# Attention, normalisation and a group-routed mixture of experts over 2048 tokens

A Trainium2 kernel in raw Bass, and a series of changes to it. Each change is traced through the code, then its result is given.

The kernel projects queries, keys and values, stores bf16 splits of queries and keys in DRAM scratch, and reloads them as row tensors into three slots. For eight groups of four heads, PE writes the scores for the maxima into banks 5 to 7, scores into banks 0 to 3 and attention values into bank 4; DVE reduces the maxima, ACT takes exponentials and Pool masks the diagonal blocks. The issue orders of PE, ACT and Pool come from a small schedule model, `attention_order`. A tail then transposes, projects and normalises the result, routes the tokens, and runs 17 up and down units for each of four token chunks. Every dependence between engines is an explicit counting semaphore.

## The inputs

The reference program's inputs, by name, type and shape:

~~~text
L0_attn_x: float32 [2, 1024, 128]
L0_attn_Wq: float32 [128, 128]
L0_attn_bq: float32 [128]
L0_attn_Wk: float32 [128, 128]
L0_attn_bk: float32 [128]
L0_attn_Wv: float32 [128, 128]
L0_attn_bv: float32 [128]
L0_attn_Wo: float32 [128, 128]
L0_attn_bo: float32 [128]
L0_attn_attn_scale: float32 [1]
L0_ffn_gate_weight: float32 [32, 128]
L0_ffn_e_score_correction_bias: float32 [32]
L0_ffn_experts_gate_up: float32 [32, 128, 128]
L0_ffn_experts_down: float32 [32, 128, 64]
L0_ffn_shared_gate_w: float32 [128, 128]
L0_ffn_shared_up_w: float32 [128, 128]
L0_ffn_shared_down_w: float32 [128, 128]
~~~

## The kernel

This version passes the check below. Parts that the changes do not touch are left out, as marked.

~~~python
import concourse.bass as bass
from concourse import mybir
from concourse.alu_op_type import AluOpType as ALU
from contextlib import ExitStack
P = 128
B, T, C = 2, 1024, 128
HEADS, D = 16, 8
CHUNK = 64
E, I, TOP_K = 32, 64, 6
N_GROUP, TOPK_GROUP = 8, 4
ROUTE_SCALE = 2.5
EPS = 1e-5
BANK = 512
NTOK = B * T
NT = NTOK // P
NC = NTOK // BANK
KT = T // P
HG = 4
GPB = HEADS // HG
NG = B * GPB
STRIP = P // HG
NS = 3
NPAIR = E // 2
WIDE_G = N_GROUP + 8 - TOPK_GROUP
WIDE_E = E + 8 - TOP_K
NU = NPAIR + 1
ROWS_QK = 48
HALF_ROWS = 64
K_EXP = ROWS_QK + 3
PER_HALF = HG // 2
ONES = float.fromhex("0x1.007f000000000p+0")
PART_QT = ((3, 2, 1, 0), (6, 5, 4))
PART_KEYS = HG * KT // 2
# ... lines 34 to 47 left out
def max_entries():
    entries, waiting = [], []
    for g in range(NG):
        for part in range(2):
            units = [("unit", g, part, cells, half_) for cells in max_cells(part) for half_ in range(2)]
            entries += units[0:TOP_AFTER] + waiting + units[TOP_AFTER:]
            waiting = [("top", g, part, None, None)]
    return entries + waiting
TOP_AFTER = 4
MAX_RING = 3
ENTRIES = max_entries()
NM = sum(2 * len(max_cells(part)) for part in range(2))
READS_THROUGH, TOPS_THROUGH = ([sum(e[0] == kind for e in ENTRIES[:k + 1]) for k in range(len(ENTRIES))]
                               for kind in ("unit", "top"))
FIRST_OF = {e[1]: k for k, e in reversed(list(enumerate(ENTRIES))) if e[0] == "unit"}
TOP_ENTRY = {(e[1], e[2]): k for k, e in enumerate(ENTRIES) if e[0] == "top"}
PART_STARTS = {next(k for k, e in enumerate(ENTRIES) if e[:3] == ("unit", g, part)) for g in range(NG) for part in range(2)}
LAST_OF = {(e[1], e[2]): k for k, e in enumerate(ENTRIES) if e[0] == "unit"}
def blocks():
    lower = [kt for pair in zip(range(KT - 1, KT // 2 - 1, -1), range(KT // 2 - 1, -1, -1)) for kt in pair]
    return [(kt, 0) for kt in lower] + [(kt, 1) for kt in range(KT - 1, KT // 2 - 1, -1)]
BLOCKS = blocks()
NB = len(BLOCKS)
LOWER = KT
QCOLS = [P * (kt + 1) - BANK if h else min(BANK, P * (kt + 1)) for kt, h in BLOCKS]
DIAGONAL = [kt // (KT // 2) == h for kt, h in BLOCKS]
NDIAG = sum(DIAGONAL)
DIAG_BEFORE = [sum(DIAGONAL[:c]) for c in range(NB)]
SLOTS = 4
def exp_units():
    return [(c, js) for c, m in enumerate(QCOLS) for js in (((0, 1),) if 2 * m <= BANK else ((0,), (1,)))]
EXPU = exp_units()
NE = len(EXPU)
EXPS_UP_TO = [sum(u[0] <= c for u in EXPU) for c in range(NB)]
PROJ_BANK = 6
TAIL_BANKS = (6, 7, 5, 4)
RAW_SLOTS = 6
QUAD = 4
CB = 4
FIRST_TAIL = ([("out", 0, t) for t in range(QUAD)] + [("turn", 0, 0), ("proj", 0, 0)]
              + [("out", 1, t) for t in range(QUAD)] + [("turn", 1, 0), ("x1T", 0, 0), ("logit", 0, 0), ("proj", 1, 0),
                                                        ("comb", 0, 0), ("x1T", 1, 0)])
LATE_AT = {2: (0, "logit", 1, 0), 6: (1, "out", 0, 0), 7: (1, "out", 0, 1), 8: (1, "out", 0, 2), 10: (1, "out", 0, 3),
           11: (0, "comb", 1, 0), 12: (1, "turn", 0, 0), 13: (1, "proj", 0, 0), 19: (1, "x1T", 0, 0),
           20: (1, "out", 1, 0), 21: (1, "logit", 0, 0), 22: (1, "out", 1, 1), 25: (1, "out", 1, 2),
           27: (1, "out", 1, 3), 29: (1, "turn", 1, 0), 30: (1, "proj", 1, 0), 31: (1, "comb", 0, 0),
           36: (1, "x1T", 1, 0), 38: (1, "logit", 1, 0), 47: (1, "comb", 1, 0)}
NORM_AT = {15: 2, 32: 3}
ROUTER_AT = {4: 1, 23: 2, 40: 3}
SLICES = ((0,), (1, 2), (3,), (4,), (5,), (6,), (7,))
PLACE = {(0, *step): (k % 2, k // 2 + 1) for k, step in enumerate(FIRST_TAIL)}
PLACE.update({step: (2 + n % 2, n // 2 + 1) for n, step in enumerate(LATE_AT.values())})
LAST = -3e38
BIAS_BEHIND = ((0, 0), (0, 2), (1, 1), (2, 1))
POOL_RANK = {"first": 0, "split": 1, "values": 2, "bias": 2, "unit": 3, "mask": 4}
BETWEEN_MASKS = [c for c in range(LOWER) if DIAGONAL[c]][:3]
def attention_order():
    ev = [(g, n) for g in range(NG) for n in range(NE)]
    mm = [(0, k) for k in range(len(ENTRIES))]
    vv = [(g, n) for g in range(NG) for n in range(NB)]
    hop, rows_latency, load = 240, 6500, 7500
    LEAD = 1.5
    t = act = dve = pool = tail_ready = 0.0
# ... lines 111 to 118 left out
    def run_act(until):
        nonlocal act, pool
        while act_todo:
            what, g, n, ready, cost = min(act_todo, key=lambda a: max(a[3], act))
            start = max(ready, act)
            if start > until:
                return
            act_todo.remove((what, g, n, ready, cost))
            act = start + cost
            act_order.append((what, g, n))
# ... lines 129 to 135 left out
    def run_pool(until):
        nonlocal pool
        while pool_todo:
            task = min(pool_todo, key=lambda a: (max(a[3], pool), POOL_RANK[a[0]]))
            what, g, n, ready, cost = task
            if max(ready, pool) > until:
                return
            pool_todo.remove(task)
            pool = max(ready, pool) + cost
            pool_order.append((what, g, n))
            if what == "split":
                top_done[g, n] = pool + hop
            elif what == "mask":
                masked[g, n] = pool + hop
                k = BETWEEN_MASKS.index(n) if n in BETWEEN_MASKS else -1
                if k == 1 and g + 1 < NG:
                    pool_todo.append(("values", g + 1, 0, pool, 750))
                if (g, k) in BIAS_BEHIND:
# ... lines 154 to 156 left out
    def ready_e():
        k = i["e"]
        g, n = ev[k]
        c = EXPU[n][0]
        out = max(top_done.get((g, BLOCKS[c][1]), 1e18) + rows_latency, x_done.get(ev[k - 2], 1e18) if k >= 2 else 0)
        last = NB * g + c - SLOTS
        if last >= 0:
            out = max(out, v_done.get((last // NB, last % NB), 1e18) - 300)
        return out
    def ready_m():
        k = i["m"]
        kind, g, part, _, _ = ENTRIES[k]
        if k / (NM + 2) - i["e"] / NE > LEAD and i["e"] < len(ev):
            return 1e18
        out = m_done.get(k - MAX_RING, 0)
        if kind == "top":
            out = max(out, joined.get(g, 1e18) if part == 0 else m_done[LAST_OF[g, part]] + hop)
        if g >= NS:
            out = max(out, e_done.get((g - NS, NE - 1), 1e18) + load)
        return out
    def ready_v():
        g, c = vv[i["v"]]
        out = x_done.get((g, EXPS_UP_TO[c] - 1), 1e18)
        if DIAGONAL[c]:
            out = max(out, masked.get((g, c), 1e18))
        if c == 0:
            out = max(out, copied.get((g - 1, 1), 1e18))
        elif c == LOWER:
            out = max(out, copied.get((g, 0), 1e18))
        return out
    def ready_t():
        return tail_ready if i["m"] == len(mm) else 1e18
    while any(i[k] < len(s) for k, s in streams.items()):
        run_act(t)
        run_pool(t)
        ready = [(f(), rank, k) for rank, (k, f, s) in enumerate(
            (("t", ready_t, tt), ("m", ready_m, mm), ("e", ready_e, ev), ("v", ready_v, vv))) if i[k] < len(s)]
        now = [c for c in ready if c[0] <= t]
        others = [max(a[3], act) for a in act_todo] + [max(a[3], pool) for a in pool_todo]
        if not now and others and min(c[0] for c in ready) > min(others):
            run_act(min(others))
            run_pool(min(others))
            continue
        when, _, k = min(now, key=lambda c: c[1]) if now else min(ready)
        t = max(t, when)
        if k == "e":
# ... lines 203 to 224 left out
        elif k == "t":
            kind, q, _ = FIRST_TAIL[i[k]]
            if kind == "x1T":
                masks_before.append(sum(x_done.get((g, EXPS_UP_TO[c] - 1), 1e18) <= x1_ready - 2700
                                        for g in range(NG) for c in range(NB) if DIAGONAL[c]))
            t += {"proj": 900, "logit": 400, "comb": 250}.get(kind, 250)
            tail_ready = t + lag[kind]
# ... lines 232 to 257 left out
def build(nc, a, out):
    f32, bf16, f32r = mybir.dt.float32, mybir.dt.bfloat16, mybir.dt.float32r
    ACT, AX = mybir.ActivationFunctionType, mybir.AxisListType
    ctx = ExitStack()
    with ctx:
        def sb(name, shape, dt):
            return ctx.enter_context(nc.sbuf_tensor(name, shape, dt))
        def sem(name):
            return ctx.enter_context(nc.semaphore(name))
# ... lines 267 to 277 left out
        w_down = sb("w_down", [P, NU, P], f32)
        x = sb("x", [P, NT, C], f32)
        Vg = sb("Vg", [P, 2, KT, HG, STRIP], f32)
        rows_q = sb("rows_q", [P, NS, PER_HALF * T], bf16)
# ... lines 282 to 287 left out
        mn = sb("mn", [PART_KEYS, 2, P], f32)
        oT = sb("oT", [P, NG, T], f32)
        rec = sb("rec", [P, 2, HEADS], f32)
        stats = sb("stats", [P, NT, 6], f32)
        mv = sb("mv", [P, NT, 2], f32)
        ve, half, rstd = (sb(n, [P, NT], f32) for n in ("ve", "half", "rstd"))
        csum, cs2 = sb("csum", [P, KT], f32), sb("cs2", [P, KT], f32)
        with ExitStack() as early:
            def first(name, shape, dt):
                return early.enter_context(nc.sbuf_tensor(name, shape, dt))
            xT, V = first("xT", [P, NTOK], f32), first("V", [P, NT, C], f32)
            wq, wk, wv, bvr = (first(n, [P, C], f32) for n in ("wq", "wk", "wv", "bvr"))
            first("filler", [P, 4 * C], f32)
# ... lines 301 to 313 left out
        def piece_of(n):
            at[0] += n
            return work[:, at[0] - n:at[0]]
# ... lines 317 to 322 left out
        ps = ctx.enter_context(nc.psum_tensor("ps", [P, 8 * BANK], f32))
        def bank(n, cols=BANK, at=0):
            return ps[:, n * BANK + at:n * BANK + at + cols]
        wq_loaded = sem("wq_loaded")
        proj_loaded = sem("proj_loaded")
        xT_loaded = [sem(f"xT_loaded_{n}") for n in range(NC)]
        wv_loaded = sem("wv_loaded")
        mask_consts_loaded = sem("mask_consts_loaded")
        v_consts_loaded = sem("v_consts_loaded")
# ... lines 332 to 338 left out
        split_steps = sem("split_steps")
        parts_ready = sem("parts_ready")
        parts_stored = [sem("parts_stored_0"), sem("parts_stored_1")]
        v_projected = sem("v_projected")
        v_ready = sem("v_ready")
        slot0_cleared = sem("slot0_cleared")
        slots_cleared = sem("slots_cleared")
        rows_loaded = [sem(f"rows_loaded_{n}") for n in range(NS)]
        max_rows_loaded = [[sem(f"max_rows_loaded_{part}_{n}") for n in range(NS)] for part in range(2)]
        max_scores = sem("max_scores")
# ... lines 349 to 393 left out
        def pairs(i):
            return i - (i + NU - 1) // NU
        def wait_read(eng, i):
            if i % NU:
                eng.wait_ge(gated_ready, pairs(i + 1))
            else:
                eng.wait_ge(hidden_ready, i + 1)
        MAX_BANK = 5
        VALUES = 4
        def max_bank(k):
            return MAX_BANK + k % MAX_RING
        def maxima_of(plane):
            of = mx[:, plane * PART_KEYS:(plane + 1) * PART_KEYS]
            return of, of.rearrange("p (j q) -> p j q", q=KT // 2)
        def wait_max_bank(pe, k):
            if ENTRIES[k][0] == "unit":
                pe.wait_ge(max_read, READS_THROUGH[k])
            else:
                pe.wait_ge(tops_copied, TOPS_THROUGH[k])
        ACC, BACK = 6, 7
        BACK_AT = {48: 0, 53: 1, 58: 2}
        SUM_AT = {at + 2: n for at, n in BACK_AT.items()}
        STORE_AT = {at + 9: n for at, n in SUM_AT.items() if n < NC - 2}
        ROOTS = ((2, 2 * QUAD), (3, 3 * QUAD), *((4 + n, QUAD * n) for n in range(NC)))
        def place(step):
            which, count = PLACE[step]
            return tail_read[which], count, bank(TAIL_BANKS[which])
        def wait_step(eng, step):
            read, count, _ = place(step)
            eng.wait_ge(read, count)
        def load_row_tensor(eng, g, which):
            b, r = g // GPB, slice((g % GPB) * STRIP, (g % GPB + 1) * STRIP)
            s, dst = g % NS, (rows_q, rows_k)[which]
            for half_ in range(2):
# ... lines 428 to 435 left out
                for row, n, src in spans:
                    eng.dma_start(dst[at + row:at + row + n, s, :], src).then_inc(rows_loaded[s], 16)
        ROWS_ALL = 12 * 16
        MAX_ROWS_ALL = 2 * 16
# ... lines 440 to 442 left out
        def _(sp):
            def load_chunk(n):
                sp.dma_start(xT[:, n * BANK:(n + 1) * BANK],
                             a["xT"][:, n * BANK:(n + 1) * BANK]).then_inc(xT_loaded[n], 16)
# ... lines 447 to 451 left out
            sp.dma_start(bk[:, :], a["bk"]).then_inc(proj_loaded, 16)
            sp.dma_start(wv[:, :], a["wvT"]).then_inc(wv_loaded, 16)
            for n in range(1, NC):
                load_chunk(n)
# ... lines 456 to 461 left out
            def load_rows(g):
                if g == GPB:
                    sp.wait_ge(parts_stored[1], 16 * NC)
                load_row_tensor(sp, g, 0)
                load_row_tensor(sp, g, 1)
            def store_parts(n):
                q_or_k, n4 = n % 2, n // 2
                sp.wait_ge(parts_ready, n + 1)
                half_batch = slice((n4 % 2) * BANK, (n4 % 2 + 1) * BANK)
                sp.dma_start(scr[q_or_k, n4 // 2][:, :, half_batch].rearrange("h c t -> c h t"),
                             parts[:, n, :, :]).then_inc(parts_stored[n4 // 2], 16)
# ... lines 473 to 476 left out
            load_row_tensor(sp, 0, 0)
            sp.wait_ge(rows_loaded[0], ROWS_ALL)
            for n in range(NC, 2 * NC):
                store_parts(n)
# ... lines 481 to 487 left out
            def load_unit(u):
                if u >= RAW_SLOTS:
                    sp.wait_ge(unit_split_steps, 2 * (u - RAW_SLOTS + 1))
                sp.dma_start(w_raw[:, u % RAW_SLOTS, :],
                             a["unitT"][:, u, 0:2 * P]).then_inc(unit_loaded[u % RAW_SLOTS], 16)
# ... lines 493 to 505 left out
            def store_output(n):
                sp.wait_ge(y_ready, QUAD * (n + 1))
                sp.dma_start(out[n * BANK:(n + 1) * BANK, :].rearrange("(t p) c -> p t c", p=P),
                             yy[:, n % 2, :, :]).then_inc(out_stored[n % 2], 16)
            u = 0
            for g in range(NG):
# ... lines 512 to 517 left out
                if 1 <= g <= NG - NS:
                    sp.wait_ge(exp_scores, NE * g)
                    load_rows(g + NS - 1)
                for _ in range(3):
                    if u < NU:
                        load_unit(u)
                        u += 1
            sp.wait_ge(exp_scores, NE * (NG - 2))
            for n in range(NC):
                sp.wait_ge(comb_stored[n], 16)
# ... lines 528 to 543 left out
        def _(pool):
# ... lines 545 to 553 left out
            def values(g):
                pool.wait_ge(v_consts_loaded, 16 * 2)
                pool.wait_ge(v_ready, 2 * (g // GPB + 1))
                if g >= 2:
                    pool.wait_ge(values_used, NB * (g - 1))
                c0 = (g % GPB) * STRIP
                src = V[:, (g // GPB) * KT:(g // GPB + 1) * KT, c0:c0 + STRIP]
                bias = bvr[:, c0:c0 + STRIP].rearrange("p (j d) -> p j d", d=D)
                pool.tensor_tensor(Vg[:, g % 2, :, :, 0:D], src.rearrange("p k (j d) -> p k j d", d=D),
                                   bias.unsqueeze(1).to_broadcast([P, KT, HG, D]), ALU.add).then_inc(values_ready, 1)
                pool.wait_ge(values_ready, g + 1)
            def mask(g, c):
                pool.wait_ge(exps_ready, NE * g + EXPS_UP_TO[c])
                at = QCOLS[c] - P
                v = probs[:, c % SLOTS, :, :]
# ... lines 569 to 577 left out
            def split_unit(u):
                pool.wait_ge(unit_loaded[u % RAW_SLOTS], 16 * (u // RAW_SLOTS + 1))
                pool.tensor_copy(w_hi[:, u, :], w_raw[:, u % RAW_SLOTS, :]).then_inc(unit_split_steps, 1)
                pool.wait_ge(unit_split_steps, 2 * u + 1)
                pool.tensor_tensor(w_lo[:, u, :], w_raw[:, u % RAW_SLOTS, :], w_hi[:, u, :],
                                   ALU.subtract).then_inc(unit_split_steps, 1)
                pool.wait_ge(unit_split_steps, 2 * u + 2)
            def root(n, at, k):
                pool.wait_ge(var_ready, n + 1)
                pool.tensor_tensor(rstd[:, at:at + k], ve[:, at:at + k], half[:, at:at + k],
                                   ALU.pow).then_inc(rstd_ready, 1)
                pool.wait_ge(rstd_ready, n + 1)
# ... lines 590 to 602 left out
            def begin():
                values(0)
            def bias(n):
                pool.wait_ge(tail_consts_loaded, 16 * 5)
                quad = x[:, QUAD * n:QUAD * (n + 1), :]
                pool.tensor_tensor(quad, quad, bob[:, :].unsqueeze(1).to_broadcast([P, QUAD, C]),
                                   ALU.add).then_inc(x_biased, 1)
                pool.wait_ge(x_biased, n + 1)
# ... lines 611 to 631 left out
        def _(act):
# ... lines 633 to 635 left out
            for n in range(2 * NC):
                act.wait_ge(proj_done, n + 1)
                if n >= 2:
                    act.wait_ge(parts_ready, n - 1)
                how = dict(scale=scale[:, 0:1], bias=bqs[:, 0:1]) if n % 2 == 0 else dict(bias=bk[:, 0:1])
                act.activation(q32[:, n % 2, :], bank(PROJ_BANK + n % 2), ACT.Identity, **how).then_inc(proj_copied, 1)
                act.activation(parts[:, n, 0, :], bank(PROJ_BANK + n % 2), ACT.Identity, **how).then_inc(proj_copied, 1)
            act.wait_ge(parts_stored[0], 16 * NC)
            act.wait_ge(slot0_cleared, 2)
            load_row_tensor(act, 0, 1)
            for n in range(NC):
                act.wait_ge(v_projected, n + 1)
                act.copy(V[:, 4 * n:4 * n + 4, :], bank(n).rearrange("p (t c) -> p t c", c=C)).then_inc(v_ready, 1)
            def exponentials(g, n):
                c, js = EXPU[n]
                cols, per = QCOLS[c], len(js)
                act.wait_ge(exp_scores, NE * g + n + 1)
                if NB * g + c >= SLOTS:
                    act.wait_ge(values_used, NB * g + c - SLOTS + 1)
# ... lines 655 to 658 left out
                else:
                    src, dst = src[:, :, 0:cols], dst[:, :, js[0], :]
                act.activation(dst, src, ACT.Exp).then_inc(exps_ready, 1)
            def copy_top(g, part):
                k = TOP_ENTRY[g, part]
                if g >= 1:
                    act.wait_ge(max_split, 2 * g + part - 1)
                act.wait_ge(tops_ready, 2 * g + part + 1)
                act.activation(mn[:, part, :], bank(max_bank(k), P)[0:PART_KEYS, :], ACT.Copy,
                               scale=-1.0).then_inc(tops_copied, 1)
            def copy_output(g, h):
                act.wait_ge(values_used, NB * g + (NB if h else LOWER))
                act.copy(oT[:, g, h * BANK:(h + 1) * BANK], bank(VALUES)).then_inc(output_copied[h], 1)
            def tail_step(step):
                b, kind, q, _ = step
                n, (o, count, src) = 2 * b + q, place(step)
                if kind == "turn":
                    act.wait_ge(out_by_channel, n + 1)
                    act.copy(attT[:, :], src).then_inc(o, 1)
                elif kind == "x1T":
                    act.wait_ge(x1_by_channel, n + 1)
                    if n == 0:
                        act.wait_ge(values_ready, NG)
                    act.copy(x1hi[:, n * BANK:(n + 1) * BANK], src).then_inc(x1_high, 1)
                elif kind == "logit":
                    act.wait_ge(logits_ready, n + 1)
                    if b:
                        act.wait_ge(comb_ready, q + 1)
                    act.activation(ex[:, q * QUAD * E:(q + 1) * QUAD * E], src[:, 0:QUAD * E], ACT.Exp,
                                   scale=-1.0).then_inc(o, 1)
                elif kind == "comb":
                    act.wait_ge(comb_by_expert, n + 1)
                    cols = slice(n * BANK, (n + 1) * BANK)
                    act.copy(combT[:, cols], src[0:E, :]).then_inc(o, 1)
                    act.wait_ge(o, count)
                    act.dma_start(a["weights"][:, cols], combT[:, cols]).then_inc(comb_stored[n], 16)
            def gate(i):
                act.wait_ge(gates_ready, i + 1)
                if i >= 2:
                    wait_read(act, i - 2)
                act.activation(sg[:, i % 2, :], bank(i % 2), ACT.Silu).then_inc(silu_ready, 1)
            for kind, g, n in act_order:
                if kind == "x":
# ... lines 702 to 711 left out
            def expert_sum(n):
                act.wait_ge(down_done, NU * (n + 1))
                if n >= 2:
                    act.wait_ge(sum_by_token, n - 1)
                act.copy(moT[:, n % 2, :], bank(ACC)).then_inc(sum_copied, 1)
            for i in range(NC * NU + 1):
                if i >= NU and i % NU == 2:
# ... lines 719 to 725 left out
        def _(dve):
            for at in (HALF_ROWS // 2, 3 * HALF_ROWS // 2):
                dve.memset(rows_k[at:at + HALF_ROWS // 2, 0, :].bitcast(f32), ONES).then_inc(slot0_cleared, 1)
            for n in range(2 * NC):
# ... lines 730 to 735 left out
                dve.tensor_tensor(parts[:, n, 2, :], r32[:, s, :], parts[:, n, 1, :],
                                  ALU.subtract).then_inc(parts_ready, 1)
            def reduce(k):
                _, g, part, cells, half_ = ENTRIES[k]
                (j, qt, _, m, _, first), per = cells[0], len(cells)
                j += half_ * PER_HALF
                if g >= 1 and k in PART_STARTS:
                    dve.wait_ge(tops_ready, TOPS_THROUGH[k] if part else 2 * g - 1)
                dve.wait_ge(max_scores, READS_THROUGH[k])
                src = bank(max_bank(k), per * m).rearrange("p (j m) -> p j m", j=per)
                if per == 4:
                    at = PART_KEYS + KT // 2 * j + qt % (KT // 2)
                    src = src.rearrange("p (b j) m -> p b j m", b=2)
                    dst = mx[:, at:at + 2 * PART_KEYS].rearrange("p (b n) -> p b n", b=2)[:, :, 0:KT:KT // 2]
                else:
                    dst = maxima_of(part if first else 2)[1][:, j:j + per, qt % (KT // 2)]
                dve.tensor_reduce(dst, src, AX.X, ALU.max).then_inc(max_read, 1)
                if part == 1 and k == LAST_OF[g, 0] + 1:
                    dve.wait_ge(max_read, READS_THROUGH[k - 1])
# ... lines 755 to 765 left out
            def steps_before(n):
                steps[0] += n
                return steps[0] - n
# ... lines 769 to 782 left out
            def residual(step):
                n, (done, _, src) = 2 * step[0] + step[2], place(step)
                dve.wait_ge(projected, n + 1)
                quad = x[:, QUAD * n:QUAD * (n + 1), :]
                dve.tensor_tensor(quad, src.rearrange("p (t c) -> p t c", c=C), quad, ALU.add).then_inc(done, 1)
            def statistics(step):
                n = 2 * step[0] + step[2]
                wait_step(dve, step)
                for t in range(QUAD * n, QUAD * (n + 1)):
                    dve.bn_stats(stats[:, t, :], x[:, t, :]).then_inc(stats_ready, 1)
            def aggregate(n, before):
                dve.wait_ge(stats_ready, before + QUAD)
                for t in range(QUAD * n, QUAD * (n + 1)):
                    dve.bn_aggr(mv[:, t, :], stats[:, t, :]).then_inc(moments_ready, 1)
                dve.wait_ge(moments_ready, before + QUAD)
                quad = slice(QUAD * n, QUAD * (n + 1))
                dve.tensor_scalar(ve[:, quad], mv[:, quad, 1], EPS, None, ALU.add).then_inc(var_ready, 1)
            def first_norm(n, before):
                dve.wait_ge(rstd_ready, before + 1)
                for t in range(QUAD * n, QUAD * (n + 1)):
                    dve.tensor_scalar(x[:, t, :], x[:, t, :], mv[:, t, 0:1], rstd[:, t:t + 1],
                                      ALU.subtract, ALU.mult).then_inc(x1_normed, 1)
            def x1_low(step):
                n, (done, _, src) = 2 * step[0] + step[2], place(step)
                dve.wait_ge(x1_high, n + 1)
                cols = slice(n * BANK, (n + 1) * BANK)
                dve.tensor_tensor(x1lo[:, cols], src, x1hi[:, cols], ALU.subtract).then_inc(done, 1)
# ... lines 810 to 913 left out
            def second_sum(n):
                dve.wait_ge(sum_by_token, n + 1)
                if n >= 2:
                    dve.wait_ge(out_stored[n % 2], 16 * (n // 2))
                dve.tensor_tensor(yy[:, n % 2, :, :], bank(BACK).rearrange("p (t c) -> p t c", c=C),
                                  x[:, QUAD * n:QUAD * (n + 1), :], ALU.add).then_inc(y_summed, 1)
            def second_norm(n, step):
# ... lines 921 to 934 left out
            for i in range(NC * NU):
# ... lines 936 to 940 left out
                dve.wait_ge(silu_ready, i + 1)
                dve.wait_ge(ups_ready, i + 1)
                if i >= 2:
                    dve.wait_ge(down_done, i - 1)
                if u:
                    dve.tensor_tensor(au[:, i % 2, :], bank(2 + i % 2), sg[:, i % 2, :],
                                      ALU.mult).then_inc(gated_ready, 1)
                    dve.wait_ge(gated_ready, pairs(i + 1))
# ... lines 949 to 952 left out
                else:
                    dve.tensor_tensor(hh[:, i % 2, :], bank(2 + i % 2), sg[:, i % 2, :],
                                      ALU.mult).then_inc(hidden_ready, 1)
                if i == 1:
                    x1_low((0, "x1T", 1, 0))
            dve.wait_ge(sum_by_token, NC)
            for t in range(QUAD):
                dve.bn_stats(stats[:, NT - QUAD + t, :], bank(BACK, P, t * P)).then_inc(stats_ready, 1)
            aggregate(NC - 1, QUAD * (4 + NC - 1))
            dve.wait_ge(out_stored[(NC - 1) % 2], 16 * ((NC - 1) // 2))
            dve.wait_ge(rstd_ready, 4 + NC)
            for t in range(NT - QUAD, NT):
                dve.tensor_scalar(yy[:, (NC - 1) % 2, t % QUAD, :], bank(BACK, P, t % QUAD * P), mv[:, t, 0:1],
                                  rstd[:, t:t + 1], ALU.subtract, ALU.mult).then_inc(y_ready, 1)
        @block.tensor
        def _(pe):
            def project_values(t):
                n = t // QUAD
                mm = pe.matmul(bank(n, P, t % QUAD * P), xT[:, t * P:(t + 1) * P], wv[:, :], start=True, stop=True)
                if t % QUAD == QUAD - 1:
                    mm.then_inc(v_projected, 1)
            pe.wait_ge(wq_loaded, 16)
            for n in range(2 * NC):
                if n == 1:
                    pe.wait_ge(proj_loaded, 64)
                if n % 2 == 0:
                    pe.wait_ge(xT_loaded[n // 2], 16)
                if n >= 2:
                    pe.wait_ge(proj_copied, 2 * (n - 1))
                n4 = n // 2
                pe.matmul(bank(PROJ_BANK + n % 2), (wq, wk)[n % 2][:, :], xT[:, n4 * BANK:(n4 + 1) * BANK],
                          start=True, stop=True).then_inc(proj_done, 1)
                if n == 1:
                    pe.wait_ge(wv_loaded, 16)
                if n >= 1:
                    project_values(2 * n - 2)
                    project_values(2 * n - 1)
            project_values(NT - 2)
            project_values(NT - 1)
            def max_entry(k):
                kind, g, part, cells, half_ = ENTRIES[k]
                s = g % NS
                if k >= MAX_RING:
                    wait_max_bank(pe, k - MAX_RING)
                if kind == "top":
                    if g == 0:
                        pe.wait_ge(v_consts_loaded, 16 * 2)
                    if part == 0:
                        pe.wait_ge(max_joined, g + 1)
                    else:
                        pe.wait_ge(max_read, READS_THROUGH[LAST_OF[g, part]])
                    pe.transpose(bank(max_bank(k), P)[0:PART_KEYS, :], maxima_of(part)[0],
                                 ident[:, :]).then_inc(tops_ready, 1)
                    return
                if k == FIRST_OF[g]:
                    pe.wait_ge(rows_loaded[s], ROWS_ALL * (g // NS + 1))
                    if g == 0:
                        pe.wait_ge(mask_consts_loaded, 16 * 4)
                        pe.wait_ge(proj_copied, 4 * NC)
                r0 = half_ * HALF_ROWS
                for j, qt, k0, m, at, first in cells:
                    q = rows_q[r0:r0 + ROWS_QK, s, j * T + qt * P:j * T + (qt + 1) * P]
                    mm = pe.matmul(bank(max_bank(k), m, at), q,
                                   rows_k[r0:r0 + ROWS_QK, s, j * T + k0:j * T + k0 + m],
                                   start=True, stop=not first, tile_position=(r0, 0))
                    for piece, cols in ((0, CHUNK), (1, P)) if first else ():
                        mm = pe.matmul(bank(max_bank(k), cols, at), ident_of[piece][r0:r0 + HALF_ROWS, :],
                                       mask_of[piece][r0:r0 + HALF_ROWS, 0:cols], start=False, stop=piece == 1,
                                       tile_position=(r0, 0))
                mm.then_inc(max_scores, 1)
            def exp_unit(g, n):
# ... lines 1024 to 1028 left out
                if g == 0 and n < 2:
                    pe.wait_ge(v_ready, 2 * n + 2)
                if NE * g + n >= 2:
                    pe.wait_ge(exps_ready, NE * g + n - 1)
                for a_, j in enumerate(js):
                    for half_ in range(2):
                        r = slice(half_ * HALF_ROWS, half_ * HALF_ROWS + K_EXP)
                        q0 = j * T + upper * BANK
                        mm = pe.matmul(bank((n % 2) * 2 + half_, cols, a_ * cols),
                                       rows_k[r, s, j * T + kt * P:j * T + (kt + 1) * P],
                                       rows_q[r, s, q0:q0 + cols],
                                       start=True, stop=True, tile_position=(half_ * HALF_ROWS, 0))
                mm.then_inc(exp_scores, 1)
            def values(g, c):
                (kt, upper), cols = BLOCKS[c], QCOLS[c]
                if c == 0:
                    pe.wait_ge(values_ready, g + 1)
                    if g >= 1:
                        pe.wait_ge(output_copied[1], g)
                elif c == LOWER:
                    pe.wait_ge(output_copied[0], g + 1)
                pe.wait_ge(exps_ready, NE * g + EXPS_UP_TO[c])
                if DIAGONAL[c]:
                    pe.wait_ge(squares_masked, 2 * (NDIAG * g + DIAG_BEFORE[c] + 1))
                for j in range(HG):
                    mm = pe.matmul(bank(VALUES, cols)[STRIP * j:STRIP * (j + 1), :],
                                   Vg[:, g % 2, kt, j, :], probs[:, c % SLOTS, j, 0:cols],
                                   start=c in (0, LOWER), stop=c in (LOWER - 1, NB - 1),
                                   tile_position=(0, STRIP * j), skip_group_check=True)
                mm.then_inc(values_used, 1)
            def tail_step(step):
                b, kind, q, i = step
                n, (done, count, dst) = 2 * b + q, place(step)
                if count > 1:
                    pe.wait_ge(done, count - 1)
                elif b == 0 and kind == "out":
                    pe.wait_ge(max_read, NM * NG)
                    pe.wait_ge(tops_copied, 2 * NG)
                else:
                    pe.wait_ge(output_copied[1], NG)
                if kind == "out":
                    if q == 0 and i == 0:
                        for h in range(2):
                            pe.wait_ge(output_copied[h], GPB * (b + 1))
                    t = QUAD * q + i
                    for g in range(GPB):
                        mm = pe.transpose(dst[:, g * P:(g + 1) * P], oT[:, b * GPB + g, t * P:(t + 1) * P],
                                          ident[:, :])
                    mm.then_inc(out_by_token, 1)
                elif kind == "turn":
                    wait_step(pe, (b, "out", q, QUAD - 1))
                    wait_step(pe, (b, "out", q, QUAD - 2))
                    for t in range(QUAD):
                        mm = pe.transpose(dst[:, t * P:(t + 1) * P], att[:, t * C:(t + 1) * C], ident[:, :])
                    mm.then_inc(out_by_channel, 1)
                elif kind == "proj":
                    wait_step(pe, (b, "turn", q, 0))
                    for t in range(QUAD):
                        mm = pe.matmul(dst[:, t * P:(t + 1) * P], attT[:, t * P:(t + 1) * P], wo[:, :],
                                       start=True, stop=True)
                    mm.then_inc(projected, 1)
                elif kind == "x1T":
                    pe.wait_ge(x1_normed, QUAD * (n + 1))
                    for t in range(QUAD):
                        mm = pe.transpose(dst[:, t * P:(t + 1) * P], x[:, QUAD * n + t, :], ident[:, :])
                    mm.then_inc(x1_by_channel, 1)
                elif kind == "logit":
                    wait_step(pe, (b, "x1T", q, 0))
                    pe.wait_ge(gate_split, 2)
                    for t in range(QUAD):
                        cols = slice((QUAD * n + t) * P, (QUAD * n + t + 1) * P)
                        o = dst[:, t * E:(t + 1) * E]
                        pe.matmul(o, x1hi[:, cols], gate_hi[:, :], start=True, stop=False)
                        pe.matmul(o, x1hi[:, cols], gate_lo[:, :], start=False, stop=False)
                        mm = pe.matmul(o, x1lo[:, cols], gate_hi[:, :], start=False, stop=True)
                    mm.then_inc(logits_ready, 1)
                else:
                    pe.wait_ge(comb_ready, n + 1)
                    for t in range(QUAD):
                        mm = pe.transpose(dst[0:E, t * P:(t + 1) * P], comb3[:, QUAD * q + t, :], ident[:, :])
                    mm.then_inc(comb_by_expert, 1)
            def up(i, halves=(0, 1)):
                n, u = i // NU, i % NU
                cols = slice(n * BANK, (n + 1) * BANK)
                for half_ in halves:
                    dst, ready = ((bank(i % 2), gates_ready), (bank(2 + i % 2), ups_ready))[half_]
                    if i >= 2 and half_ == 0:
                        pe.wait_ge(silu_ready, i - 1)
                    if i >= 2 and half_ == 1:
                        wait_read(pe, i - 2)
                    w = slice(half_ * P, (half_ + 1) * P)
                    pe.matmul(dst, w_hi[:, u, w], x1hi[:, cols], start=True, stop=False)
                    pe.matmul(dst, w_hi[:, u, w], x1lo[:, cols], start=False, stop=False)
                    pe.matmul(dst, w_lo[:, u, w], x1hi[:, cols], start=False, stop=True).then_inc(ready, 1)
            for kind, g, n in pe_order:
                if kind == "e":
                    exp_unit(g, n)
                elif kind == "m":
                    max_entry(n)
                elif kind == "v":
                    i = n - (NB - 3)
                    if g == NG - 1 and i in (0, 1):
                        if i == 0:
                            pe.wait_ge(unit_split_steps, 2 * NU)
                            pe.wait_ge(exps_ready, NE * NG - 1)
                            up(0, (0,))
                            up(1, (0,))
                            pe.wait_ge(exps_ready, NE * NG)
                        up(i, (1,))
                    values(g, n)
                else:
                    tail_step((0, *FIRST_TAIL[n]))
            def down(i):
                n, u = i // NU, i % NU
                if i == 0:
                    pe.wait_ge(downs_loaded, 16)
                    wait_step(pe, (0, "comb", 0, 0))
                pe.wait_ge(hidden_ready, i + 1)
                if u == 0 and n >= 1:
                    pe.wait_ge(sum_copied, n)
                pe.matmul(bank(ACC), w_down[:, u, :], hh[:, i % 2, :], start=u == 0,
                          stop=u == NU - 1).then_inc(down_done, 1)
            def back(n):
                pe.wait_ge(sum_copied, n + 1)
                if n == 0:
                    wait_step(pe, (0, "x1T", 1, 0))
                else:
                    pe.wait_ge(y_summed, n)
                for t in range(QUAD):
                    mm = pe.transpose(bank(BACK, P, t * P), moT[:, n % 2, t * P:(t + 1) * P], ident[:, :])
                mm.then_inc(sum_by_token, 1)
            def residual_first():
                pe.wait_ge(y_summed, NC - 1)
                pe.wait_ge(x1_normed, NT)
                pe.matmul(bank(BACK), ident[:, :], x[:, NT - QUAD:NT, :].rearrange("p t c -> p (t c)"),
                          start=True, stop=True)
            def add_sum():
                pe.wait_ge(sum_copied, NC)
                for t in range(QUAD):
                    mm = pe.matmul(bank(BACK, P, t * P), moT[:, (NC - 1) % 2, t * P:(t + 1) * P], ident[:, :],
                                   start=False, stop=True, skip_group_check=True)
                mm.then_inc(sum_by_token, 1)
            for h in range(2):
                pe.wait_ge(output_copied[h], NG)
            for i in range(NC * NU + 2):
                if 2 <= i < NC * NU:
                    up(i)
                if i in BACK_AT:
                    back(BACK_AT[i])
# ... lines 1178 to 1184 left out
def kernel(**inputs):
# ... lines 1186 to 1191 left out
    def by_depth(w):
        return w.reshape(GPB, HG, D, -1).transpose(0, 2, 1, 3).reshape(C, -1)
# ... lines 1194 to 1216 left out
    for name, array in arrays.items():
        array = np.ascontiguousarray(array)
        feeds[f"in_{name}"] = array
        a[name] = nc.dram_tensor(f"in_{name}", array.shape, mb.dt.from_np(array.dtype), kind="ExternalInput").ap()
    a["scratch"] = nc.dram_tensor("scratch", (2, B, 3, C, T), mb.dt.bfloat16).ap()
    a["weights"] = nc.dram_tensor("weights", (E, NTOK), mb.dt.float32).ap()
    out = nc.dram_tensor("out", (NTOK, C), mb.dt.float32, kind="ExternalOutput").ap()
# ... lines 1224 to 1227 left out
~~~

## The check

Each version is built for the chip and then run in the instruction-level simulator with its race detector on. The run must end, and the outputs must be finite and agree with the reference within bounds. A version can fail by a data race (a PSUM bank conflict among them), a semaphore race, a deadlock, NaN or inf, wrong values, a read of memory that it has not written, or a refusal by the build. The simulator fills memory that was never written with NaN and refuses most reads of bytes that still belong to an earlier tile.

## Change 1, to the kernel above

~~~diff
--- before.py
+++ after.py
@@ -80,6 +80,7 @@
 NE = len(EXPU)
 EXPS_UP_TO = [sum(u[0] <= c for u in EXPU) for c in range(NB)]
 PROJ_BANK = 6
+VALUES_AT_PARTS, VALUES_AT_ROWS = {4: 6, 7: 7, 10: 8}, 13
 TAIL_BANKS = (6, 7, 5, 4)
 RAW_SLOTS = 6
 QUAD = 4
@@ -982,13 +983,13 @@
                 n4 = n // 2
                 pe.matmul(bank(PROJ_BANK + n % 2), (wq, wk)[n % 2][:, :], xT[:, n4 * BANK:(n4 + 1) * BANK],
                           start=True, stop=True).then_inc(proj_done, 1)
-                if n == 1:
-                    pe.wait_ge(wv_loaded, 16)
-                if n >= 1:
-                    project_values(2 * n - 2)
-                    project_values(2 * n - 1)
-            project_values(NT - 2)
-            project_values(NT - 1)
+            pe.wait_ge(wv_loaded, 16)
+            for t in range(NT):
+                if t in VALUES_AT_PARTS:
+                    pe.wait_ge(parts_ready, VALUES_AT_PARTS[t])
+                if t == VALUES_AT_ROWS:
+                    pe.wait_ge(rows_loaded[0], ROWS_ALL // 3)
+                project_values(t)
             def max_entry(k):
                 kind, g, part, cells, half_ = ENTRIES[k]
                 s = g % NS
~~~

The change moves every `project_values` call behind the query and key projections and paces them with waits on `parts_ready` and on a third of `rows_loaded[0]`. Two things are to be checked: whether `rows_loaded[0]` may be waited on at `ROWS_ALL // 3` while several DMAs raise it, and whether `parts_ready` reaches 6, 7 and 8 without needing a later `project_values`.

`ROWS_ALL` is 12 * 16 = 192, so the new wait asks `rows_loaded[0]` for 64. Row slot 0 is filled by `load_row_tensor(sp, 0, 0)` on SP and `load_row_tensor(act, 0, 1)` on ACT. Every DMA of both ends in `.then_inc(rows_loaded[s], 16)`, twelve in all, and no wait separates the two queues. The count 64 is therefore four loads' worth out of twelve, and any four may supply it. The Trainium skill page "DMA: Bandwidth & Descriptors" adds that early engine completions of one DMA can fill the count meant for another. The wait names no definite set of loads, which is a semaphore race.

`parts_ready` is raised by DVE alone, once for each of eight projections. All eight are issued ahead of `project_values(0)`, so 6, 7 and 8 are reached.

A chip would compute the same numbers: `project_values(13)` reads only `xT` and `wv`, and `max_entry` waits for the full 192 before reading rows. The check still rejects the ambiguous wait.

Verdict: it fails with a semaphore race.

Result: the version failed with a semaphore race.

~~~text
SemaphoreRace: PE (I-3615) waits for semaphore $135 rows_loaded_0 >= 64, which can be met by SP (I-78) (incremented it to 16), SP (I-79) (incremented it to 32), Activation (I-1171) (incremented it to 48), SP (I-80) (incremented it to 64) and also by Activation (I-1173) (incremented it to 112), SP (I-82) (incremented it to 128), Activation (I-1174) (incremented it to 144), SP (I-83) (incremented it to 160): on hardware the wait may pass after either.
~~~

## Change 2, to the kernel above

~~~diff
--- before.py
+++ after.py
@@ -80,6 +80,7 @@
 NE = len(EXPU)
 EXPS_UP_TO = [sum(u[0] <= c for u in EXPU) for c in range(NB)]
 PROJ_BANK = 6
+VALUES_AT_PARTS = {3: 6, 6: 7, 9: 8}
 TAIL_BANKS = (6, 7, 5, 4)
 RAW_SLOTS = 6
 QUAD = 4
@@ -982,13 +983,11 @@
                 n4 = n // 2
                 pe.matmul(bank(PROJ_BANK + n % 2), (wq, wk)[n % 2][:, :], xT[:, n4 * BANK:(n4 + 1) * BANK],
                           start=True, stop=True).then_inc(proj_done, 1)
-                if n == 1:
-                    pe.wait_ge(wv_loaded, 16)
-                if n >= 1:
-                    project_values(2 * n - 2)
-                    project_values(2 * n - 1)
-            project_values(NT - 2)
-            project_values(NT - 1)
+            pe.wait_ge(wv_loaded, 16)
+            for t in range(NT):
+                if t in VALUES_AT_PARTS:
+                    pe.wait_ge(parts_ready, VALUES_AT_PARTS[t])
+                project_values(t)
             def max_entry(k):
                 kind, g, part, cells, half_ = ENTRIES[k]
                 s = g % NS
~~~

The change moves every `project_values` call behind the query and key projections and paces three of them with waits on `parts_ready`. Two things are to be checked: whether `parts_ready` reaches 6, 7 and 8 without ACT or DVE first needing `v_projected`, and whether banks 0 to 3 are copied to `V` before `exp_unit` writes them.

`parts_ready` is raised by DVE once per turn of `for n in range(2 * NC)`, eight in all, from ACT's copies of banks 6 and 7. PE now issues all eight projections before `project_values(0)`. Its projection 7 waits for `proj_copied` at 12, so copies 0 to 5 are done by then, and projections 6 and 7 need nothing further from PE. ACT makes all its projection copies before the loop holding `act.wait_ge(v_projected, n + 1)`. The counts 6, 7 and 8 thus come from work ahead of every held `project_values` call, and no circle closes.

`project_values(t)` writes bank `t // QUAD`, banks 0 to 3, and raises `v_projected` at `t` = 3, 7, 11 and 15. ACT copies bank `n` to `V` after count `n + 1` and raises `v_ready`. `exp_unit(0, 0)` writes banks 0 and 1 after `v_ready` at 2; `exp_unit(0, 1)` writes banks 2 and 3 after 4. Maxima use banks 5 to 7 and values bank 4. Each projected bank is therefore copied before it is overwritten.

Verdict: it passes the check.

Result: the version passed the check.

## Change 3, on top of change 2

~~~diff
--- before.py
+++ after.py
@@ -80,7 +80,7 @@
 NE = len(EXPU)
 EXPS_UP_TO = [sum(u[0] <= c for u in EXPU) for c in range(NB)]
 PROJ_BANK = 6
-VALUES_AT_PARTS = {3: 6, 6: 7, 9: 8}
+VALUES_AT_PARTS, VALUES_AT_ROWS = {4: 6, 7: 7, 10: 8}, 13
 TAIL_BANKS = (6, 7, 5, 4)
 RAW_SLOTS = 6
 QUAD = 4
~~~

The change moves the three `parts_ready` waits one `project_values` call later each and defines the constant `VALUES_AT_ROWS`. Two things are to be checked: whether `parts_ready` reaches 6, 7 and 8 without needing the `project_values` calls held behind those waits, and whether the reads of row slot 0 are ordered after `rows_loaded[0]` with no code using `VALUES_AT_ROWS`.

`VALUES_AT_PARTS` now holds keys 4, 7 and 10, all inside `range(NT)`, with counts 6, 7 and 8. `parts_ready` gains 1 from DVE for each of the `2 * NC` = 8 projections. PE has issued all eight before the loop over `t`, and ACT copies them before its first `act.wait_ge(v_projected, n + 1)`. `project_values(0)` to `project_values(3)` run ahead of the first wait. Count 8 therefore depends on no call held behind it, and every wait is met.

Row slot 0 is filled by SP and ACT, with 16 per DMA on `rows_loaded[0]` and `ROWS_ALL` = 12 * 16 = 192 for both tensors. The loop over `t` tests only `VALUES_AT_PARTS`; `project_values` reads `xT` and `wv`, not rows. `FIRST_OF[0]` is entry 0, and `max_entry(0)` waits for the whole 192 before its matmuls. A wait for the full sum leaves no choice of which loads met it. Exponential units of group 0 become ready in `attention_order` only after `top_done`, so they stand behind entry 0 on PE. The twelve loads of slot 0 for group 0 that raise `rows_loaded[0]` are complete before any read of the slot.

Verdict: it passes the check.

Result: the version passed the check.
